# A change to a kernel

A Trainium2 kernel in raw Bass. Each change is traced through the code before it is run; then its result is given, and at the end why.

## The inputs

The reference program's inputs, by name, type and shape:

~~~text
x: float32 [16, 128, 128]
ctx_1024: float32 [16, 128, 128]
mask_BxS2_bf1: bool [16, 128]
L0_xattn_W_Q: float32 [128, 128]
L0_xattn_W_K: float32 [128, 128]
L0_xattn_W_V: float32 [128, 128]
L0_xattn_W_O: float32 [128, 128]
L0_ffn_rhs: float32 [128, 128]
L1_xattn_Wq: float32 [128, 128]
L1_xattn_bq: float32 [128]
L1_xattn_Wk: float32 [128, 128]
L1_xattn_bk: float32 [128]
L1_xattn_Wv: float32 [128, 128]
L1_xattn_bv: float32 [128]
L1_xattn_Wo: float32 [128, 128]
L1_xattn_bo: float32 [128]
L1_ffn_router_w: float32 [128, 8]
L1_ffn_w_gate: float32 [8, 128, 64]
L1_ffn_w_up: float32 [8, 128, 64]
L1_ffn_w_down: float32 [8, 64, 128]
L1_ffn_ws_gate: float32 [128, 128]
L1_ffn_ws_up: float32 [128, 128]
L1_ffn_ws_down: float32 [128, 128]
~~~

## The kernel

This version passes the check below. Parts that the changes do not touch are left out, as marked.

~~~python
from contextlib import ExitStack
import numpy as np
import concourse.bass as bass
from concourse import mybir
F32 = mybir.dt.float32
F32R = mybir.dt.float32r
BF16 = mybir.dt.bfloat16
U8 = mybir.dt.uint8
ALU = mybir.AluOpType
ACT = mybir.ActivationFunctionType
AX = mybir.AxisListType
B, S, D = 16, 128, 128
GB = 4
NG = B // GB
T = GB * S
H0, DH0 = 8, 16
H1, DH1 = 16, 8
NE, FE, FS = 8, 64, 128
NC = NE * FE // 128
NB = NC + 1
TOPK = 6
EPS = 1e-5
MAGIC = 12582912.0
INV127 = float(np.float32(1.0) / np.float32(127.0))
# ... lines 25 to 40 stand in the diff
    "A1": ["ctxT", "K0", "K1", "qT", "lnT2"],
    "C0": [f"max{u}" for u in range(0, 16, 4)] + [f"s{u}" for u in range(0, 16, 3)] + ["TO0", "T3", "G0", "G2", "G4"],
    "C1": [f"max{u}" for u in range(1, 16, 4)] + [f"s{u}" for u in range(1, 16, 3)] + ["TO1", "lg", "G1", "G3"],
    "C2": [f"max{u}" for u in range(2, 16, 4)] + [f"s{u}" for u in range(2, 16, 3)] + ["OT", "lgT", "U0", "U2", "U4"],
    "C3": [f"max{u}" for u in range(3, 16, 4)] + ["AV01", "O1p", "U1", "U3"],
    "D": ["MT", "AV23", "WtT", "W0", "W1", "W2", "W3"],
}
BANK_OF = {use: bank for bank, uses in BANK_USES.items() for use in uses}
def upto(g, use):
    uses = BANK_USES[BANK_OF[use]]
    return g * len(uses) + uses.index(use) + 1
def first_group(g):
    return isinstance(g, int) and g == 0
def wait(eng, sem, value):
    if not (isinstance(value, int) and value <= 0):
        eng.wait_ge(sem, value)
def build(nc, x_d, ctx_d, mask_d, pack_d, out_d):
    with ExitStack() as stack:
        def sb(name, shape, dt=F32):
            return stack.enter_context(nc.sbuf_tensor(name, shape, dt))
        def sem(name):
            return stack.enter_context(nc.semaphore(name))
        pack = sb("pack", [128, KEPT])
        def const(name):
            return pack[:, COL[name][0]:COL[name][1]]
# ... lines 66 to 72 stand in the diff
        guL = sb("guL", [128, 2, NB, 128], F32R)
        rhsq = sb("rhsq", [128, 128], BF16)
# ... lines 75 to 81 stand in the diff
        m8 = sb("m8", [B, S], U8)
        mf = sb("mf", [B, S])
        mcol = sb("mcol", [128, B])
        mkeep = sb("mkeep", [128, B])
        mfill = sb("mfill", [128, B])
        mtmp = sb("mtmp", [128, 3, B])
        mkeep4, mfill4 = sb("mkeep4", [128, GB]), sb("mfill4", [128, GB])
        xin, ctx = sb("xin", [128, GB, D]), sb("ctx", [128, GB, D])
        mk8 = sb("mk8", [128, GB, S], U8)
        mrow, omk, mdiag, fill = (sb(n, [128, GB, S]) for n in ("mrow", "omk", "mdiag", "fill"))
# ... lines 92 to 94 left out
        lnx = [sb(f"lnx{i}", [128, GB, D]) for i in (0, 1, 3)]
        lnx.insert(2, lnx[0])
        lnT0, ctxT, cfT = (sb(n, [128, T]) for n in ("lnT0", "ctxT", "cfT"))
        lnT2 = lnT0
        Qm0 = sb("Qm0", [128, 4, T])
        Kg0 = sb("Kg0", [128, 2, T])
        Vm0 = sb("Vm0", [128, GB, H0, 32])
        negM0 = sb("negM0", [128, S], F32R)
        E0 = [sb(f"E0_{i}", [128, H0, S]) for i in range(2)]
        hs = sb("hs", [128, 6, S])
        hsum = [sb(f"hsum{i}", [128, S]) for i in range(2)]
        hrec = [sb(f"hrec{i}", [128, S]) for i in range(2)]
        O0T = sb("O0T", [128, T])
        x1, x2, xb, x3, y3 = (sb(n, [128, GB, D]) for n in ("x1", "x2", "xb", "x3", "y3"))
        amax, lscale, lrec = (sb(n, [128, GB]) for n in ("amax", "lscale", "lrec"))
# ... lines 110 to 128 stand in the diff
        O1T = sb("O1T", [128, T])
        T3h, T3l = sb("T3h", [128, T], F32R), sb("T3l", [128, T], F32R)
        lgs = sb("lgs", [128, T])
        tk = {n: sb(f"tk_{n}", [128, GB]) for n in ("nmax", "sum", "rec")}
        tke, tkp, rank, Wt = (sb(n, [128, GB, NE]) for n in ("tke", "tkp", "rank", "Wt"))
# ... lines 134 to 145 stand in the diff
        s_mask, s_x, s_ctx, s_mk, s_out = sem("s_mask"), sem("s_x"), sem("s_ctx"), sem("s_mk"), sem("s_out")
        zeroed = sem("zeroed")
        cst = {n: sem("c_" + n) for n in ("ones", "act", "dve", "mf", "psT", "mcol", "psN", "mtmp", "masks", "rq",
                                          "psR", "psC", "cb", "wlo", "whi")}
        mk = {n: sem("mk_" + n) for n in ("row", "diag", "four", "fill")}
        ln = [{n: sem(f"ln{i}_{n}") for n in ("stats", "mv", "var", "rstd", "shift", "out")} for i in range(4)]
        scored0, m0_ready, biased0, exp0 = sem("scored0"), sem("m0_ready"), sem("biased0"), sem("exp0")
        hs_step, hsum_ready, hrec_ready, attn0, av0 = (sem(n) for n in ("hs_step", "hsum_ready", "hrec_ready", "attn0", "av0"))
# ... lines 154 to 161 stand in the diff
        wxh_ready = sem("wxh_ready")
        hid_ready, y_drained = sem("hid_ready"), sem("y_drained")
        down_done = sem("down_done")
        def flat(ap):
            return ap.rearrange("p b d -> p (b d)")
# ... lines 167 to 169 left out
        def skewed(eng, stage_a, both, stage_c):
            stage_a(0)
            with eng.Fori(1, NG - 1) as g:
                both(g)
            both(NG - 1)
            stage_c(NG - 1)
        def has_next(g):
            return not (isinstance(g, int) and g == NG - 1)
        @block.sync
        def _(sp):
            def load_x(g):
                if not first_group(g):
                    sp.wait_ge(drained["A0"], upto(g - 1, "O0p"))
                sp.dma_start(xin[:], x_d[bass.ts(g, GB)].rearrange("b t d -> t b d")).then_inc(s_x, 16)
            def load_ctx(g):
                if not first_group(g):
                    sp.wait_ge(full["A0"], upto(g - 1, "cfT"))
# ... lines 187 to 202 stand in the diff
            load_x(0)
            sp.dma_start(m8[:], mask_d).then_inc(s_mask, 16)
            at = 0
            for i, end in enumerate(SPLITS):
                sp.dma_start(pack[:, at:end], pack_d[:, at:end]).then_inc(s_pack[i], 16)
# ... lines 208 to 225 stand in the diff
            p = nc.gpsimd
# ... lines 227 to 233 stand in the diff
            def rstd(i, g):
                pool.wait_ge(ln[i]["var"], g + 1)
                p.tensor_tensor(lnrs[i][:], lnve[i][:], nhalf[:], ALU.pow).then_inc(ln[i]["rstd"], 1)
            def masks(g):
                pool.wait_ge(mk["row"], g + 1)
                wait(pool, mk["fill"], g * GB)
                p.tensor_tensor(omk[:], ones[:].unsqueeze(1).to_broadcast([128, GB, 128]), mrow[:], ALU.subtract)
                p.tensor_tensor(mdiag[:], mrow[:], ident.unsqueeze(1).to_broadcast([128, GB, 128]),
                                ALU.mult).then_inc(mk["diag"], 1)
            def headsum(g, b):
# ... lines 244 to 246 left out
                if b >= 2 or not first_group(g):
                    pool.wait_ge(hrec_ready, n - 1)
                p.tensor_tensor(hs[:, 0:4], e[:, 0:4], e[:, 4:8], ALU.add).then_inc(hs_step, 1)
                pool.wait_ge(hs_step, 2 * n + 1)
                p.tensor_tensor(hs[:, 4:6], hs[:, 0:2], hs[:, 2:4], ALU.add).then_inc(hs_step, 1)
                pool.wait_ge(hs_step, 2 * n + 2)
                p.tensor_tensor(hsum[b % 2][:], hs[:, 4], hs[:, 5], ALU.add).then_inc(hsum_ready, 1)
            def bias_residual(g):
                pool.wait_ge(x2_ready, g + 1)
                pool.wait_ge(cst["cb"], 1)
                if not first_group(g):
                    pool.wait_ge(drained["C3"], upto(g - 1, "O1p"))
                p.tensor_tensor(xb[:], x2[:], cb1[:].unsqueeze(1).to_broadcast([128, GB, D]), ALU.add).then_inc(xb_ready, 1)
            def mix(m):
                pool.wait_ge(tks["ge"], m + 1)
                tri = const("tri").rearrange("p (i j) -> p i j", i=NE).unsqueeze(1).to_broadcast([128, GB, NE, NE])
                p.tensor_tensor(gmix[:], ge[:], tri, ALU.mult).then_inc(tks["mix"], 1)
            def stage_a(g):
# ... lines 265 to 267 left out
                pool.wait_ge(s_pack[0], 16)
                pool.wait_ge(s_pack[1], 16)
                pool.wait_ge(s_pack[2], 16)
# ... lines 271 to 279 left out
            def both(g):
# ... lines 281 to 290 left out
            def stage_c(m):
                rstd(3, m)
                mix(m)
            skewed(pool, stage_a, both, stage_c)
        @block.scalar
        def _(act):
            a = nc.scalar
            def wfull(use, g):
                act.wait_ge(full[BANK_OF[use]], upto(g, use))
            def normalize(i, src, g):
                act.wait_ge(ln[i]["shift"], g + 1)
                if i == 0:
                    wait(act, full["A1"], prev(g, "lnT2"))
                elif i == 1:
                    wait(act, q_int, g)
                elif i == 2:
                    act.wait_ge(full["A0"], upto(g, "lnT0"))
                for b in range(GB):
                    ins = a.activation(lnx[i][:, b], src[:, b], ACT.Identity, bias=lnnm[i][:, b:b + 1],
                                       scale=lnrs[i][:, b:b + 1])
# ... lines 311 to 316 left out
            def a1_t(g):
                wfull("lnT0", g)
                a.copy(lnT0[:], bank["A0"]).then_inc(drained["A0"], 1)
                wfull("ctxT", g)
                a.copy(ctxT[:], bank["A1"]).then_inc(drained["A1"], 1)
            def a1_q(g):
                wfull("Q0", g)
                wait(act, biased0, GB * g)
                for j in range(4):
                    ins = a.activation(Qm0[:, j], bank["A0"], ACT.Copy, scale=mask0[:, j:j + 1])
                ins.then_inc(drained["A0"], 1)
            def a1_v(g):
                wfull("V0", g)
                wait(act, av0, GB * g)
                dst = bass.AP(tensor=Vm0[:].tensor, offset=0, ap=[[GB * H0 * 32, 128], [64, GB * 4], [48, 2], [1, DH0]])
                a.copy(dst, bank["A0"].rearrange("p (n j d) -> p n j d", j=2, d=DH0)).then_inc(drained["A0"], 1)
            def a2_exp(g, b):
                n = GB * g + b
                act.wait_ge(biased0, n + 1)
                if b >= 2 or not first_group(g):
                    act.wait_ge(av0, n - 1)
                a.activation(E0[b % 2][:].rearrange("p h q -> p (h q)"), psA[:, :], ACT.Exp, scale=0.25).then_inc(exp0, 1)
            def a3_o0(g):
                act.wait_ge(av0, GB * g + GB)
                wait(act, full["A0"], prev(g, "O0p"))
                a.copy(O0T[:], bank["O"]).then_inc(o0_drained, 1)
            def a3_ctx(g):
                wfull("cfT", g)
# ... lines 345 to 354 stand in the diff
                for b in range(GB):
                    dst = bass.AP(tensor=VS1[:].tensor, offset=b * H1 * 64,
                                  ap=[[GB * H1 * 64, 128], [4 * 64, 4], [72, 4], [1, DH1]])
                    src = bank["A0"][:, 128 * b:128 * b + 128].rearrange("p (w j d) -> p w j d", w=4, j=4)
                    ins = a.activation(dst, src, ACT.Copy, scale=mkeep4[:, b:b + 1])
                ins.then_inc(drained["A0"], 1)
            def a3_t2(g):
# ... lines 362 to 371 stand in the diff
                if u == 8:
                    act.wait_ge(av_even, 2 * m + 1)
                elif u == 12:
                    act.wait_ge(full["C3"], upto(m, "AV01"))
                a.activation(E1[u // 4 % 2][:, u % 4].rearrange("p j q -> p (j q)"), bank[BANK_OF[use]], ACT.Exp,
                             scale=SCALE1).then_inc(drained[BANK_OF[use]], 1)
            def c1_out(m, half):
                use = ("AV01", "AV23")[half]
                wfull(use, m)
                a.copy(OU[:, 2 * half:2 * half + 2].rearrange("p b w q -> p (b w q)"),
                       bank[BANK_OF[use]]).then_inc(drained[BANK_OF[use]], 1)
            def c2_oT(m):
                wfull("OT", m)
                a.copy(O1T[:], bank["C2"]).then_inc(drained["C2"], 1)
            def c2_ln(m):
                normalize(3, x3, m)
            def c2_t(m):
                wfull("T3", m)
                a.copy(T3h[:], bank["C0"]).then_inc(t3h_ready, 1)
            def c2_router(m):
                wfull("lg", m)
                a.copy(lgs[0:NE, :], bank["C1"][0:NE, :]).then_inc(drained["C1"], 1)
            def c2_exp(m):
                act.wait_ge(drained["C2"], upto(m, "lgT"))
                a.activation(tke[:], tke[:], ACT.Exp).then_inc(tks["exp"], 1)
            def c2_w(m):
                wfull("WtT", m)
                a.copy(Wx[0:NE, :], bank["D"][0:NE, :]).then_inc(wxh_ready, 1)
# ... lines 400 to 416 stand in the diff
                a1_t(g)
                a1_q(g)
                act.wait_ge(zeroed, 10)
                a1_v(g)
                for b in range(GB):
                    a2_exp(g, b)
                    if b == 0:
                        late_constants()
# ... lines 425 to 430 stand in the diff
                a3_t2(g)
                a3_q1(g)
                a1_ln(g + 1)
            def both(g):
# ... lines 435 to 444 left out
                    if b == 2:
                        c1_out(m, 0)
                c1_out(m, 1)
                a3_ctx(g)
# ... lines 449 to 454 stand in the diff
                c2_t(m)
                c2_router(m)
                c2_exp(m)
                c2_silu(m, 0)
# ... lines 459 to 466 left out
                if has_next(g):
                    a1_ln(g + 1)
            def stage_c(m):
                for u in range(16):
                    c1_exp(m, u)
                    if u == 11:
                        c1_out(m, 0)
                c1_out(m, 1)
                c2_oT(m)
                c2_ln(m)
                c2_t(m)
                c2_router(m)
                c2_exp(m)
                c2_silu(m, 0)
                c2_silu(m, 1)
                c2_w(m)
                for i in range(2, NB):
                    c2_silu(m, i)
            skewed(act, stage_a, both, stage_c)
        @block.vector
        def _(dve):
            v = nc.vector
            def wfull(use, g):
                dve.wait_ge(full[BANK_OF[use]], upto(g, use))
            def stats(i, src, g):
# ... lines 492 to 500 left out
                v.tensor_scalar(lnve[i][:], lnmv[i][:, :, 1], EPS, None, ALU.add).then_inc(ln[i]["var"], 1)
            def shift(i, g):
                dve.wait_ge(ln[i]["rstd"], g + 1)
                v.scalar_tensor_tensor(out=lnnm[i][:], in0=lnmv[i][:, :, 0], scalar=-1.0, in1=lnrs[i][:],
                                       op0=ALU.mult, op1=ALU.mult).then_inc(ln[i]["shift"], 1)
            def a1_mask(g):
                dve.wait_ge(s_mk, 16 * g + 16)
                wait(dve, mk["diag"], g)
                v.tensor_copy(mrow[:], mk8[:]).then_inc(mk["row"], 1)
            def a1_k(g):
                wfull("K0", g)
                wait(dve, biased0, GB * g)
                v.tensor_copy(Kg0[0:64, 0], bank["A1"][0:64])
                v.tensor_copy(Kg0[64:128, 1], bank["A1"][64:128]).then_inc(drained["A1"], 1)
# ... lines 515 to 518 left out
            def a2_norm(g, b):
# ... lines 520 to 526 left out
                v.tensor_tensor(e[:], e[:], hrec[b % 2][:].unsqueeze(1).to_broadcast([128, H0, S]), ALU.mult).then_inc(attn0, 1)
            def a3_fill(g):
                if not first_group(g):
                    dve.wait_ge(drained["A0"], upto(g - 1, "V1"))
                    dve.wait_ge(full["A0"], upto(g - 1, "cfT"))
# ... lines 532 to 535 left out
                for b in range(GB):
                    v.scalar_tensor_tensor(out=fill[:, b], in0=omk[:, b], scalar=mfill4[:, b:b + 1], in1=mdiag[:, b],
                                           op0=ALU.mult, op1=ALU.add).then_inc(mk["fill"], 1)
            def a3_sums(g):
                if not first_group(g):
                    dve.wait_ge(full["D"], upto(g - 1, "AV23"))
                dst = bass.AP(tensor=VS1[:].tensor, offset=32, ap=[[GB * H1 * 64, 128], [H1 * 64, GB], [256, 4], [65, 4]])
# ... lines 543 to 551 stand in the diff
            def a3_stats1(g):
                dve.wait_ge(drained["A0"], upto(g, "O0p"))
                stats(1, x1, g)
            def a3_quant(g):
                dve.wait_ge(ln[1]["out"], g + 1)
                v.tensor_reduce(amax[:], lnx[1][:], AX.X, ALU.max, apply_absolute_value=True).then_inc(q_amax, 1)
                dve.wait_ge(q_amax, g + 1)
                v.tensor_scalar(lscale[:], amax[:], 1e-12, INV127, ALU.max, ALU.mult).then_inc(q_scale, 1)
# ... lines 560 to 562 left out
                for b in range(GB):
                    ins = v.tensor_scalar(qz[:, b], lnx[1][:, b], lrec[:, b:b + 1], MAGIC, ALU.mult, ALU.add)
                ins.then_inc(q_int, 1)
            def a3_qT(g):
                wfull("qT", g)
                v.tensor_scalar(qT[:], bank["A1"], -MAGIC, None, ALU.add).then_inc(drained["A1"], 1)
            def a3_x2(g):
                wfull("qmm", g)
                for b in range(GB):
                    ins = v.scalar_tensor_tensor(out=qres[:, b], in0=bank3("A0")[:, b], scalar=lscale[:, b:b + 1],
                                                 in1=rscale[:], op0=ALU.mult, op1=ALU.mult)
                ins.then_inc(drained["A0"], 1)
                dve.wait_ge(drained["A0"], upto(g, "qmm"))
                wait(dve, xb_ready, g)
                v.tensor_tensor(x2[:], x1[:], qres[:], ALU.add).then_inc(x2_ready, 1)
# ... lines 578 to 586 stand in the diff
                v.tensor_reduce(negM1[:, 4 * u:4 * u + 4], bank[BANK_OF[use]].rearrange("p (j k) -> p j k", j=4), AX.X,
                                ALU.max, negate=True).then_inc(drained[BANK_OF[use]], 1)
            def b_mx(m):
                wfull("MT", m)
                src = bank["D"][0:64, 0:128].unsqueeze(1).to_broadcast([64, 4, 128])
                v.tensor_tensor(MX[0:64], src, maskM[0:64].unsqueeze(2).to_broadcast([64, 4, 128]),
                                ALU.mult).then_inc(drained["D"], 1)
            def c2_rec(m):
                for half in range(2):
                    use = f"TO{half}"
                    wfull(use, m)
                    ps = bank[BANK_OF[use]].rearrange("p (n c) -> p n c", n=8)
                    v.reciprocal(Rq[:, half], ps[:, :, 32:36]).then_inc(rec1, 1)
                for half in range(2):
                    use = f"TO{half}"
                    ps = bank[BANK_OF[use]].rearrange("p (n c) -> p n c", n=8)
                    dve.wait_ge(rec1, 2 * m + half + 1)
                    out = Oq[:, 2 * half:2 * half + 2].rearrange("p b (n j d) -> p (b n) j d", j=4, d=DH1)
                    v.tensor_tensor(out, ps[:, :, 0:32].rearrange("p n (j d) -> p n j d", j=4),
                                    Rq[:, half].unsqueeze(3).to_broadcast([128, 8, 4, DH1]),
                                    ALU.mult).then_inc(drained[BANK_OF[use]], 1)
            def c2_x3(m):
                wfull("O1p", m)
                dve.wait_ge(xb_ready, m + 1)
                v.tensor_tensor(x3[:], bank3("C3"), xb[:], ALU.add).then_inc(drained["C3"], 1)
                dve.wait_ge(drained["C3"], upto(m, "O1p"))
                stats(3, x3, m)
            def c2_t(m):
                dve.wait_ge(t3h_ready, m + 1)
                v.tensor_tensor(T3l[:], bank["C0"], T3h[:].bitcast(F32), ALU.subtract).then_inc(drained["C0"], 1)
# ... lines 617 to 623 left out
            def c2_topk(m):
                dve.wait_ge(tks["exp"], m + 1)
                v.tensor_reduce(tk["sum"][:], tke[:], AX.X, ALU.add).then_inc(tks["sum"], 1)
# ... lines 627 to 636 left out
            def c2_keep(m):
# ... lines 638 to 640 left out
                v.tensor_reduce(rank[:], gt[:], AX.X, ALU.add).then_inc(tks["rank"], 1)
                dve.wait_ge(tks["rank"], m + 1)
                v.scalar_tensor_tensor(out=Wt[:], in0=rank[:], scalar=TOPK - 0.5, in1=tkp[:], op0=ALU.is_lt,
                                       op1=ALU.mult).then_inc(tks["w"], 1)
            def c2_w(m):
                dve.wait_ge(wxh_ready, m + 1)
                v.tensor_tensor(Wx[32:32 + NE, :], bank["D"][0:NE, :], Wx[0:NE, :].bitcast(F32),
                                ALU.subtract).then_inc(drained["D"], 1)
            def c2_hidden(m, i):
                n = NB * m + i
                bG, bU = BANK_OF[f"G{i}"], BANK_OF[f"U{i}"]
                dve.wait_ge(drained[bG], upto(m, f"G{i}"))
                wfull(f"U{i}", m)
# ... lines 654 to 665 stand in the diff
                v.tensor_tensor(y3[:], bank3("O"), x3[:], ALU.add).then_inc(y_drained, 1)
            def setup():
                dve.wait_ge(s_mask, 16)
                v.tensor_copy(mf[:], m8[:]).then_inc(cst["mf"], 1)
                dve.wait_ge(cst["psT"], 1)
                v.tensor_copy(mcol[:], bank["C0"][:, 0:B]).then_inc(cst["mcol"], 1)
# ... lines 672 to 676 left out
                v.reciprocal(mtmp[:, 1], mtmp[:, 0]).then_inc(cst["mtmp"], 1)
                v.tensor_tensor(mkeep[:], mcol[:], mtmp[:, 2], ALU.add).then_inc(cst["masks"], 1)
                dve.wait_ge(cst["mtmp"], 3)
                v.tensor_tensor(mfill[:], mcol[:], mtmp[:, 1], ALU.mult).then_inc(cst["masks"], 1)
# ... lines 681 to 689 stand in the diff
                dve.wait_ge(cst["rq"], 2)
                v.reciprocal(rtmp[:, 2:3], rtmp[:, 1:2]).then_inc(cst["rq"], 1)
                dve.wait_ge(cst["rq"], 3)
                v.tensor_scalar(rq[:, 0], const("rhsT"), rtmp[:, 2:3], MAGIC, ALU.mult, ALU.add).then_inc(cst["rq"], 1)
                v.tensor_copy(rq[:, 1], rtmp[:, 1:2].to_broadcast([128, 128])).then_inc(cst["rq"], 1)
                v.tensor_copy(y3[:, 0], const("bv1").to_broadcast([128, 128])).then_inc(cst["rq"], 1)
                dve.wait_ge(cst["psR"], 1)
                v.tensor_scalar(rhsq[:], bank["C2"][:, 0:128], -MAGIC, None, ALU.add)
                v.tensor_copy(rscale[:], bank["C2"][:, 128:256])
                v.tensor_tensor(cb1[:], bank["C2"][:, 256:384], const("bo1"), ALU.add).then_inc(cst["cb"], 1)
            def setup3():
# ... lines 701 to 707 stand in the diff
                dve.wait_ge(s_x, 16 * g + 16)
                stats(0, xin, g)
            def stage_a(g):
                a1_stats(g)
                dve.wait_ge(s_pack[0], 16)
# ... lines 713 to 737 left out
            def both(g):
# ... lines 739 to 783 left out
            def stage_c(m):
                for u in range(16):
                    b_max(m, u)
                b_mx(m)
                c2_rec(m)
                c2_x3(m)
                shift(3, m)
                c2_t(m)
                c2_soft(m)
                c2_topk(m)
                c2_keep(m)
                c2_hidden(m, 0)
                c2_w(m)
                for i in range(1, NB):
                    c2_hidden(m, i)
                c2_out(m)
            skewed(dve, stage_a, both, stage_c)
        @block.tensor
        def _(pe):
            t = nc.tensor
            def claim(use, g):
                bk = BANK_OF[use]
                if bk in ("A0", "A1") or BANK_USES[bk].index(use) > 0:
                    wait(pe, drained[bk], upto(g, use) - 1)
                return bank[bk]
            def done(ins, use):
                ins.then_inc(full[BANK_OF[use]], 1)
            def wdrained(use, g):
                pe.wait_ge(drained[BANK_OF[use]], upto(g, use))
# ... lines 813 to 825 left out
            def a1_p(g):
                wdrained("lnT0", g)
                project("Q0", const("wq0"), lnT0[:], g)
                wdrained("ctxT", g)
# ... lines 830 to 836 left out
            def a2_scores(g, b):
                n = GB * g + b
                if b == 0:
                    pe.wait_ge(drained["A0"], upto(g, "V0"))
                    pe.wait_ge(drained["A1"], upto(g, "K0"))
                else:
                    pe.wait_ge(exp0, n)
                cols = slice(128 * b, 128 * b + 128)
# ... lines 845 to 855 left out
            def a2_av(g, b):
                n = GB * g + b
                pe.wait_ge(attn0, n + 1)
                if b == 0:
                    wait(pe, o0_drained, g)
                cols = slice(128 * b, 128 * b + 128)
# ... lines 862 to 873 left out
            def a3_k1(g):
                wdrained("cfT", g)
# ... lines 876 to 882 left out
            def a3_o0(g):
# ... lines 884 to 888 left out
                done(ins, "O0p")
# ... lines 890 to 892 left out
            def a3_qmm(g):
                wdrained("qT", g)
# ... lines 895 to 897 left out
                done(ins, "qmm")
# ... lines 899 to 901 left out
            def a3_q1(g):
                wdrained("lnT2", g)
                project("Q1", const("wq1"), lnT2[:], g)
            def b_scores(m, u):
                b, G = divmod(u, 4)
# ... lines 907 to 913 stand in the diff
                for u in (12, 13, 14, 15):
                    wdrained(f"max{u}", m)
                ps = claim("MT", m)
                done(t.transpose(ps[:, 0:128], negM1[:], ident), "MT")
            def c1_scores(m, u):
# ... lines 919 to 930 stand in the diff
                use = ("AV01", "AV23")[b // 2]
                if b == 0:
                    pe.wait_ge(ones1_ready, m + 1)
                    wdrained("V1", m)
                if b % 2 == 0:
                    claim(use, m)
                for w in range(2):
                    cols = slice(256 * (b % 2) + 128 * w, 256 * (b % 2) + 128 * w + 128)
                    for j in range(4):
                        for k in range(2):
                            G = 2 * w + k
                            ins = t.matmul(bank[BANK_OF[use]][64 * k:64 * k + 64, cols], VS1[:, b, 4 * G + j, :],
                                           E1[b % 2][:, G, j, :], start=(j == 0), stop=(j == 3), tile_position=(0, 64 * k))
                if b % 2:
                    done(ins, use)
                else:
                    ins.then_inc(av_even, 1)
            def c2_back(m, half):
                wdrained(("AV01", "AV23")[half], m)
# ... lines 950 to 954 left out
            def c2_oT(m):
                wdrained("TO0", m)
                wdrained("TO1", m)
                turn("OT", Oq, m)
            def c2_o(m):
                wdrained("OT", m)
# ... lines 961 to 972 left out
            def c2_router(m):
                wdrained("T3", m)
                ps = claim("lg", m)
                done(split_product(ps[0:NE, :], routerH[:], routerL[:]), "lg")
            def c2_lgT(m):
                wdrained("lg", m)
# ... lines 979 to 994 left out
            def c2_w(m, i):
                if i == 1:
                    wdrained("WtT", m)
                ps = claim(f"W{i - 1}", m)
                done(t.matmul(ps, selW[:, i - 1], Wx[:], start=True, stop=True), f"W{i - 1}")
            def c2_down(m, i):
                c = (i - 1) % NB
                if i == 0:
                    wdrained("U0", m)
                    pe.wait_ge(o0_drained, min(m + 2, NG) if isinstance(m, int) else m + 2)
                else:
                    wdrained(f"W{i - 1}", m)
# ... lines 1007 to 1010 left out
            def setup():
                pe.wait_ge(s_pack[0], 16)
                pe.wait_ge(cst["mf"], 1)
                t.transpose(bank["C0"][:, 0:B], mf[:], ident[0:B, 0:B]).then_inc(cst["psT"], 1)
# ... lines 1015 to 1017 left out
            def setup2():
# ... lines 1019 to 1021 left out
                t.matmul(bank["C2"][:, 256:384], y3[:, 0], const("wo1"), start=True, stop=True).then_inc(cst["psR"], 1)
            def stage_a(g):
# ... lines 1024 to 1038 left out
                pe.wait_ge(s_pack[1], 16)
# ... lines 1040 to 1053 left out
            def both(g):
# ... lines 1055 to 1107 left out
            def stage_c(m):
                for u in range(16):
                    b_scores(m, u)
                b_turn(m)
                for b in range(GB):
                    for u in range(4):
                        c1_scores(m, 4 * b + u)
                    if b > 0:
                        c1_av(m, b - 1)
                c2_back(m, 0)
                c1_av(m, GB - 1)
                c2_back(m, 1)
                c2_oT(m)
                c2_o(m)
                c2_t(m)
                c2_router(m)
                c2_gate(m, 0)
                c2_lgT(m)
                c2_gate(m, 1)
                c2_up(m, 0)
                c2_up(m, 1)
                c2_wT(m)
                c2_down(m, 0)
                for i in range(1, NB):
                    c2_blocks(m, i)
            skewed(pe, stage_a, both, stage_c)
_INS = ["x", "ctx", "mask", "pack"]
def kernel(x, ctx_1024, mask_BxS2_bf1, L0_xattn_W_Q, L0_xattn_W_K, L0_xattn_W_V, L0_xattn_W_O, L0_ffn_rhs,
# ... lines 1136 to 1141 left out
    def experts_in(w, ws):
        return np.concatenate([arr(w).transpose(1, 0, 2).reshape(D, NE * FE), arr(ws)], axis=1)
    def experts_out(w, ws):
        return np.concatenate([arr(w).reshape(NC, 128, D), arr(ws)[None]], axis=0).transpose(1, 0, 2).reshape(128, NB * D)
    p = np.arange(128)
    j4 = np.arange(4)
    e8 = np.arange(NE)
    f = np.float32
    parts = {
        "ident": np.eye(128, dtype=f),
        "wq0": arr(L0_xattn_W_Q).T, "wk0": arr(L0_xattn_W_K).T,
        "wv01": np.concatenate([arr(L0_xattn_W_V).T, arr(L1_xattn_Wv).T], axis=1),
        "mask0": (p[:, None] // DH0 % 4 == j4).astype(f), "mask1": (p[:, None] // DH1 % 4 == j4).astype(f),
        "bq1": arr(L1_xattn_bq)[:, None], "bk1": arr(L1_xattn_bk)[:, None], "bv1": arr(L1_xattn_bv)[:, None],
        "wo0": arr(L0_xattn_W_O).T, "rhsT": arr(L0_ffn_rhs).T,
        "wq1": arr(L1_xattn_Wq).T, "wk1": arr(L1_xattn_Wk).T, "wo1": arr(L1_xattn_Wo).T,
        "bo1": np.broadcast_to(arr(L1_xattn_bo), (128, D)),
        "maskM": (p[:, None] % 4 == j4).astype(f),
        "tri": np.broadcast_to((e8[None, :] < e8[:, None]).astype(f).reshape(1, NE * NE), (128, NE * NE)),
# ... lines 1161 to 1167 stand in the diff
    arrays = {
        "x": np.ascontiguousarray(arr(x)),
        "ctx": np.ascontiguousarray(arr(ctx_1024)),
        "mask": np.ascontiguousarray(arr(mask_BxS2_bf1)).view(np.uint8),
        "pack": np.ascontiguousarray(np.concatenate([parts[n] for n, _ in PACK], axis=1)),
    }
    nc = bacc.Bacc("TRN2", target_bir_lowering=False, num_devices=1)
    ins = [nc.dram_tensor("in_" + n, arrays[n].shape, mybir.dt.from_np(arrays[n].dtype), kind="ExternalInput").ap() for n in _INS]
    out = nc.dram_tensor("out", (B, S, D), F32, kind="ExternalOutput").ap()
# ... lines 1177 to 1179 left out
~~~

## The check

Each version is built for the chip and then run in the instruction-level simulator with its race detector on. The run must end, and the outputs must be finite and agree with the reference within bounds. A version can fail by a data race, a semaphore race, a deadlock, NaN or inf, wrong values, a read of memory that it has not written, or a refusal by the build. The simulator fills memory that was never written with NaN and refuses most reads of bytes that still belong to an earlier tile. The race detector takes semaphore waits and drains, with what follows from them, as order. Queue order serves between TensorE's matmuls and transposes, except in the row-tile case below; on another engine it does not order a compute instruction's write after an earlier compute instruction's read, whatever the distance. It also counts as data races, when nothing orders them, two engines on one PSUM bank and 32-partition quadrant, reads included; two matmuls from different row tiles of one tiling mode into one bank and quadrant; and two Pool instructions in which different Q7 cores both read or both write the same 16 partitions, the cores being counted from each operand's start partition. A wait on an engine's compute instruction covers its earlier compute instructions. Most reads of SBUF or PSUM bytes last written under another tensor's name are refused, padding included.

## Change 1, to the kernel above

~~~diff
--- before.py
+++ after.py
@@ -25,16 +25,16 @@
 SCALE1 = float(np.float32(1.0) / np.sqrt(np.float32(DH1)))
 PACK = [("ident", 128), ("wq0", 128), ("wk0", 128), ("wv01", 256), ("mask0", 4), ("mask1", 4),
         ("bq1", 1), ("bk1", 1), ("bv1", 1), ("wo0", 128), ("rhsT", 128), ("wq1", 128), ("wk1", 128), ("wo1", 128),
-        ("bo1", 128), ("maskM", 4), ("tri", 64),
+        ("bo1", 128), ("maskM", 4), ("tri", 64), ("rowM", GB * 4),
         ("router", 8), ("down", NB * 128),
-        ("selM", GB * 4 * 128), ("selW", NC * 128), ("gate", NB * 128), ("up", NB * 128)]
+        ("selW", NC * 128), ("gate", NB * 128), ("up", NB * 128)]
 COL = {}
 _at = 0
 for _n, _w in PACK:
     COL[_n] = (_at, _at + _w)
     _at += _w
 NPACK = _at
-KEPT = COL["selM"][0]
+KEPT = COL["selW"][0]
 SPLITS = [COL["wo0"][0], COL["router"][0], KEPT]
 BANK_USES = {
     "A0": ["lnT0", "Q0", "V0", "cfT", "O0p", "V1", "qmm", "Q1"],
@@ -66,7 +66,7 @@
         ident, mask0, mask1, maskM = const("ident"), const("mask0"), const("mask1"), const("maskM")
         down = const("down").rearrange("p (c d) -> p c d", c=NB)
         identr = sb("identr", [128, 128], F32R)
-        selM = sb("selM", [128, GB * 4, 128], F32R)
+        rowM = sb("rowM", [128, GB * 4], F32R)
         selW = sb("selW", [128, NC, 128], F32R)
         routerH, routerL = sb("routerH", [128, NE], F32R), sb("routerL", [128, NE], F32R)
         guH = sb("guH", [128, 2, NB, 128], F32R)
@@ -75,7 +75,6 @@
         rscale = sb("rscale", [128, 128])
         rq = sb("rq", [128, 2, 128])
         rtmp = sb("rtmp", [128, 4])
-        bq1m, bk1m = sb("bq1m", [128, 4]), sb("bk1m", [128, 4])
         cb1 = sb("cb1", [128, 128])
         ones = sb("ones", [128, 128])
         nhalf = sb("nhalf", [128, GB])
@@ -110,19 +109,18 @@
         qz = sb("qz", [128, GB, D])
         qT = sb("qT", [128, T], BF16)
         qres = qz
-        Qm1 = sb("Qm1", [128, 4, T])
-        Kd1 = sb("Kd1", [128, T])
-        Kg1 = sb("Kg1", [128, 4, T])
+        Kh1, Kl1, Qh1, Ql1 = (sb(n, [128, T], F32R) for n in ("Kh1", "Kl1", "Qh1", "Ql1"))
+        KS1 = sb("KS1", [96, 4, T], F32R)
+        QS1 = sb("QS1", [96, 2, 4, 4, S], F32R)
         Km1 = sb("Km1", [128, 4, T], F32R)
-        Qd1 = sb("Qd1", [128, T], F32R)
         Qg1 = sb("Qg1", [128, 4, T], F32R)
         VS1 = sb("VS1", [128, GB, H1, 64])
         negM1 = sb("negM1", [128, 128])
         pause = sb("pause", [128, 1])
         MX = sb("MX", [128, 4, S], F32R)
         E1 = [sb(f"E1_{i}", [128, 4, 4, S]) for i in range(2)]
-        raw = [e[:].rearrange("p g j q -> p (g j q)") for e in E1]
-        raw_sel, raw_gu = raw[1][:, 0:NC * 128], raw[1][:, NC * 128:(NC + 2 * NB) * 128]
+        raw = E1[1][:].rearrange("p g j q -> p (g j q)")
+        raw_sel, raw_gu = raw[:, 0:NC * 128], raw[:, NC * 128:(NC + 2 * NB) * 128]
         OU = sb("OU", [128, GB, 2, S])
         Rq = sb("Rq", [128, 2, 8, 4])
         Oq = sb("Oq", [128, GB, D])
@@ -134,12 +132,13 @@
         ge, gt, gmix = (sb(n, [128, GB, NE, NE]) for n in ("ge", "gt", "gmix"))
         Wx = sb("Wx", [128, T], F32R)
         sg = [sb(f"sg{i}", [128, T]) for i in range(2)]
-        gu = [sb(f"gu{i}", [128, T]) for i in range(2)]
         hid = [sb(f"hid{i}", [128, T]) for i in range(2)]
         psA = stack.enter_context(nc.psum_tensor("psA", [128, 1024], F32))
         bank = {"A0": psA[:, 0:512], "A1": psA[:, 512:1024]}
         for n in ("C0", "C1", "C2", "C3", "D", "O"):
             bank[n] = stack.enter_context(nc.psum_tensor("ps" + n, [128, 512], F32))[:, :]
+        k_stack, q_stack = (nc.dram_tensor(n, (3 * D, T), F32).ap() for n in ("k_stack", "q_stack"))
+        k_part, q_part = (a.rearrange("(p s) t -> s p t", s=3) for a in (k_stack, q_stack))
         full = {b: sem(f"full_{b}") for b in BANK_USES}
         drained = {b: sem(f"drained_{b}") for b in BANK_USES}
         s_pack = [sem(f"s_pack{i}") for i in range(4)]
@@ -154,8 +153,10 @@
         o0_drained = sem("o0_drained")
         q_amax, q_scale, q_rec, q_int, q_res = (sem(n) for n in ("q_amax", "q_scale", "q_rec", "q_int", "q_res"))
         x2_ready, xb_ready = sem("x2_ready"), sem("xb_ready")
-        kd1_ready, qd1_ready, kg1_dma, qg1_dma, ones1_ready = (sem(n) for n in ("kd1_ready", "qd1_ready", "kg1_dma",
-                                                                                "qg1_dma", "ones1_ready"))
+        kh1_ready, km1_ready, qh1_ready, qg1_dma, ones1_ready = (sem(n) for n in ("kh1_ready", "kl1_ready", "qh1_ready",
+                                                                                  "qg1_dma", "ones1_ready"))
+        k_written, q_written, ks1_dma = sem("k_written"), sem("q_written"), sem("ks1_dma")
+        qs1_dma = [sem(f"qs1_dma{i}") for i in range(2)]
         rec1, av_even = sem("rec1"), sem("av_even")
         t3h_ready = sem("t3h_ready")
         tks = {n: sem("tk_" + n) for n in ("max", "exp", "sum", "rec", "p", "gt", "ge", "mix", "max2", "rank", "w")}
@@ -187,16 +188,34 @@
                     sp.wait_ge(mk["row"], g)
                 sp.dma_start(ctx[:], ctx_d[bass.ts(g, GB)].rearrange("b t d -> t b d")).then_inc(s_ctx, 16)
                 sp.dma_start(mk8[:], mask_d[bass.ts(g, GB)].partition_broadcast(128)).then_inc(s_mk, 16)
-            def keys1(g):
-                sp.wait_ge(kd1_ready, g + 1)
+            def keys_out(g):
+                sp.wait_ge(kh1_ready, g + 1)
+                sp.dma_start(k_part[0], Kh1[:].bitcast(F32)).then_inc(k_written, 16)
+                sp.dma_start(k_part[2], Kh1[:].bitcast(F32)).then_inc(k_written, 16)
+                sp.wait_ge(drained["A1"], upto(g, "K1"))
+                sp.dma_start(k_part[1], Kl1[:].bitcast(F32)).then_inc(k_written, 16)
+            def keys_in(g):
+                sp.wait_ge(k_written, 48 * g + 48)
+                sp.dma_start(KS1[:].bitcast(F32), k_stack.rearrange("(w r) t -> r w t", w=4)).then_inc(ks1_dma, 16)
+            def queries_out(g):
+                sp.wait_ge(qh1_ready, g + 1)
                 for G in range(4):
                     r = slice(32 * G, 32 * G + 32)
-                    sp.dma_start(Kg1[r, G, :], Kd1[r, :]).then_inc(kg1_dma, 16)
-            def queries1(g):
-                sp.wait_ge(qd1_ready, g + 1)
-                for G in range(4):
-                    r = slice(32 * G, 32 * G + 32)
-                    sp.dma_start(Qg1[r, G, :].bitcast(F32), Qd1[r, :].bitcast(F32)).then_inc(qg1_dma, 16)
+                    sp.dma_start(Qg1[r, G, :].bitcast(F32), Qh1[r, :].bitcast(F32)).then_inc(qg1_dma, 16)
+                for part in range(2):
+                    sp.dma_start(q_part[part], Qh1[:].bitcast(F32)).then_inc(q_written, 16)
+                sp.wait_ge(drained["A0"], upto(g, "Q1"))
+                sp.dma_start(q_part[2], Ql1[:].bitcast(F32)).then_inc(q_written, 16)
+            def queries_in(g, b):
+                if b == 0:
+                    sp.wait_ge(q_written, 48 * g + 48)
+                if b >= 2:
+                    use = f"s{4 * b - 5}"
+                    sp.wait_ge(full[BANK_OF[use]], upto(g, use))
+                src = q_stack.rearrange("(w j r) t -> j r w t", w=4, j=4)
+                for j in range(4):
+                    sp.dma_start(QS1[24 * j:24 * j + 24, b % 2, :, j].bitcast(F32),
+                                 src[j][:, :, 128 * b:128 * b + 128]).then_inc(qs1_dma[b % 2], 16)
             def store(m):
                 sp.wait_ge(y_drained, m + 1)
                 sp.dma_start(out_d[bass.ts(m, GB)].rearrange("b t d -> t b d"), y3[:]).then_inc(s_out, 16)
@@ -208,18 +227,27 @@
                 at = end
                 if i == 0:
                     load_ctx(0)
-            for i, (begin, end) in enumerate(((KEPT, COL["selW"][0]), (COL["selW"][0], NPACK))):
-                sp.dma_start(raw[i][:, 0:end - begin], pack_d[:, begin:end]).then_inc(s_pack[3], 16)
+            sp.dma_start(raw[:, 0:NPACK - KEPT], pack_d[:, KEPT:]).then_inc(s_pack[3], 16)
             def stage_a(g):
-                keys1(g)
+                keys_out(g)
                 if has_next(g):
                     load_ctx(g + 1)
+                keys_in(g)
+                if has_next(g):
                     load_x(g + 1)
-                queries1(g)
+                queries_out(g)
+                queries_in(g, 0)
+                queries_in(g, 1)
             def both(g):
+                queries_in(g - 1, 2)
+                queries_in(g - 1, 3)
                 stage_a(g)
                 store(g - 1)
-            skewed(sp, stage_a, both, store)
+            def stage_c(m):
+                queries_in(m, 2)
+                queries_in(m, 3)
+                store(m)
+            skewed(sp, stage_a, both, stage_c)
             sp.wait_ge(s_out, 16 * NG + 1)
         @block.gpsimd
         def _(pool):
@@ -227,7 +255,7 @@
             p.memset(nhalf[:], -0.5).then_inc(zeroed, 1)
             def zeros():
                 p.memset(ones[:], 1.0).then_inc(cst["ones"], 1)
-                for t in (Kg0, Vm0, VS1, Kg1, Qg1, MX, Wx, negM1, lgs):
+                for t in (Kg0, Vm0, VS1, negM1, MX, lgs, Wx, Qg1, QS1):
                     a = t[:]
                     p.memset(a.bitcast(F32) if a.dtype == F32R else a, 0.0).then_inc(zeroed, 1)
                 p.memset(y3[:], 0.0).then_inc(s_out, 1)
@@ -345,10 +373,13 @@
                 wait(act, full["A1"], prev(g, "K1"))
                 a.copy(cfT[:], bank["A0"]).then_inc(drained["A0"], 1)
             def a3_k1(g):
-                act.wait_ge(kd1_ready, g + 1)
+                wfull("K1", g)
+                wait(act, k_written, 48 * g)
+                a.activation(Kh1[:], bank["A1"], ACT.Identity, bias=const("bk1")).then_inc(kh1_ready, 1)
+            def a3_km(g):
+                act.wait_ge(kh1_ready, g + 1)
                 for j in range(4):
-                    ins = a.activation(Km1[:, j], bank["A1"], ACT.Identity, bias=bk1m[:, j:j + 1], scale=mask1[:, j:j + 1])
-                ins.then_inc(drained["A1"], 1)
+                    a.activation(Km1[:, j], Kh1[:].bitcast(F32), ACT.Copy, scale=mask1[:, j:j + 1]).then_inc(km1_ready, 1)
             def a3_v1(g):
                 wfull("V1", g)
                 act.wait_ge(mk["four"], g + 1)
@@ -362,10 +393,10 @@
                 wfull("lnT2", g)
                 a.copy(lnT2[:], bank["A1"]).then_inc(drained["A1"], 1)
             def a3_q1(g):
-                act.wait_ge(qd1_ready, g + 1)
-                for j in range(4):
-                    ins = a.activation(Qm1[:, j], bank["A0"], ACT.Identity, bias=bq1m[:, j:j + 1], scale=mask1[:, j:j + 1])
-                ins.then_inc(drained["A0"], 1)
+                wfull("Q1", g)
+                wait(act, q_written, 48 * g)
+                wait(act, qg1_dma, 64 * g)
+                a.activation(Qh1[:], bank["A0"], ACT.Identity, bias=const("bq1")).then_inc(qh1_ready, 1)
             def c1_exp(m, u):
                 use = f"s{u}"
                 wfull(use, m)
@@ -400,17 +431,18 @@
             def c2_silu(m, i):
                 wfull(f"G{i}", m)
                 if i >= 2:
-                    act.wait_ge(drained[BANK_OF[f"U{i - 2}"]], upto(m, f"U{i - 2}"))
+                    last = "U0" if i == 2 else f"W{i - 3}"
+                    act.wait_ge(drained[BANK_OF[last]], upto(m, last))
                 a.activation(sg[i % 2][:], bank[BANK_OF[f"G{i}"]], ACT.Silu).then_inc(drained[BANK_OF[f"G{i}"]], 1)
             act.wait_ge(s_pack[0], 16)
             a.copy(identr[:], ident).then_inc(cst["act"], 1)
             def late_constants():
                 act.wait_ge(s_pack[1], 16)
                 act.wait_ge(s_pack[2], 16)
-                act.wait_ge(s_pack[3], 32)
+                act.wait_ge(s_pack[3], 16)
                 a.copy(routerH[:], const("router"))
                 a.copy(guH[:].rearrange("p k c f -> p (k c f)"), raw_gu)
-                a.copy(selM[:].rearrange("p u k -> p (u k)"), raw[0])
+                a.copy(rowM[:], const("rowM"))
                 a.copy(selW[:].rearrange("p c k -> p (c k)"), raw_sel).then_inc(cst["whi"], 1)
             def stage_a(g):
                 a1_ln(g)
@@ -425,6 +457,7 @@
                 a3_ctx(g)
                 a3_o0(g)
                 a3_k1(g)
+                a3_km(g)
                 a3_v1(g)
                 normalize(1, x1, g)
                 normalize(2, x2, g)
@@ -449,6 +482,7 @@
                 a3_o0(g)
                 c2_oT(m)
                 a3_k1(g)
+                a3_km(g)
                 a3_v1(g)
                 c2_ln(m)
                 normalize(1, x1, g)
@@ -543,9 +577,10 @@
                 src = mkeep4[:].unsqueeze(2).unsqueeze(3).to_broadcast([128, GB, 4, 4])
                 v.tensor_copy(dst, src).then_inc(ones1_ready, 1)
             def a3_k1(g):
-                wfull("K1", g)
-                wait(dve, kg1_dma, 64 * g)
-                v.tensor_scalar(Kd1[:], bank["A1"], const("bk1"), None, ALU.add).then_inc(kd1_ready, 1)
+                dve.wait_ge(kh1_ready, g + 1)
+                wait(dve, k_written, 48 * g)
+                v.scalar_tensor_tensor(out=Kl1[:], in0=bank["A1"], scalar=const("bk1"), in1=Kh1[:].bitcast(F32),
+                                       op0=ALU.add, op1=ALU.subtract).then_inc(drained["A1"], 1)
             def a3_x1(g):
                 wfull("O0p", g)
                 v.tensor_tensor(x1[:], bank3("A0"), xin[:], ALU.add).then_inc(drained["A0"], 1)
@@ -578,9 +613,10 @@
                 dve.wait_ge(x2_ready, g + 1)
                 stats(2, x2, g)
             def a3_q1(g):
-                wfull("Q1", g)
-                wait(dve, qg1_dma, 64 * g)
-                v.tensor_scalar(Qd1[:], bank["A0"], const("bq1"), None, ALU.add).then_inc(qd1_ready, 1)
+                dve.wait_ge(qh1_ready, g + 1)
+                wait(dve, q_written, 48 * g)
+                v.scalar_tensor_tensor(out=Ql1[:], in0=bank["A0"], scalar=const("bq1"), in1=Qh1[:].bitcast(F32),
+                                       op0=ALU.add, op1=ALU.subtract).then_inc(drained["A0"], 1)
             def b_max(m, u):
                 use = f"max{u}"
                 wfull(use, m)
@@ -654,12 +690,12 @@
                 if i == 0:
                     v.tensor_tensor(hid[0][:], sg[0][:], bank[bU], ALU.mult).then_inc(drained[bU], 1)
                     return
-                v.tensor_tensor(gu[i % 2][:], sg[i % 2][:], bank[bU], ALU.mult).then_inc(drained[bU], 1)
+                v.tensor_tensor(sg[i % 2][:], sg[i % 2][:], bank[bU], ALU.mult).then_inc(drained[bU], 1)
                 wfull(f"W{i - 1}", m)
                 dve.wait_ge(drained[bU], upto(m, f"U{i}"))
                 if i >= 2:
                     dve.wait_ge(down_done, n - 1)
-                v.tensor_tensor(hid[i % 2][:], gu[i % 2][:], bank["D"], ALU.mult).then_inc(drained["D"], 1)
+                v.tensor_tensor(hid[i % 2][:], sg[i % 2][:], bank["D"], ALU.mult).then_inc(drained["D"], 1)
             def c2_out(m):
                 dve.wait_ge(down_done, NB * m + NB)
                 dve.wait_ge(s_out, 16 * m + 1)
@@ -681,9 +717,6 @@
                 dve.wait_ge(cst["masks"], 2)
             def setup2():
                 dve.wait_ge(s_pack[1], 16)
-                for j in range(4):
-                    v.tensor_tensor(bq1m[:, j:j + 1], mask1[:, j:j + 1], const("bq1"), ALU.mult)
-                    v.tensor_tensor(bk1m[:, j:j + 1], mask1[:, j:j + 1], const("bk1"), ALU.mult)
                 v.tensor_reduce(rtmp[:, 0:1], const("rhsT"), AX.X, ALU.max, apply_absolute_value=True).then_inc(cst["rq"], 1)
                 dve.wait_ge(cst["rq"], 1)
                 v.tensor_scalar(rtmp[:, 1:2], rtmp[:, 0:1], 1e-12, INV127, ALU.max, ALU.mult).then_inc(cst["rq"], 1)
@@ -701,7 +734,7 @@
                 dve.wait_ge(s_pack[2], 16)
                 dve.wait_ge(cst["whi"], 1)
                 v.tensor_tensor(routerL[:], const("router"), routerH[:].bitcast(F32), ALU.subtract)
-                dve.wait_ge(s_pack[3], 32)
+                dve.wait_ge(s_pack[3], 16)
                 v.tensor_tensor(guL[:].rearrange("p k c f -> p (k c f)"), raw_gu,
                                 guH[:].rearrange("p k c f -> p (k c f)").bitcast(F32), ALU.subtract).then_inc(cst["wlo"], 1)
             def a1_stats(g):
@@ -907,7 +940,7 @@
                 cols = slice(128 * b, 128 * b + 128)
                 if u == 0:
                     pe.wait_ge(qg1_dma, 64 * m + 64)
-                    wdrained("K1", m)
+                    pe.wait_ge(km1_ready, 4 * m + 4)
                 ps = claim(f"max{u}", m)
                 done(t.matmul(ps, Qg1[:, G, cols], Km1[:, :, cols], start=True, stop=True), f"max{u}")
             def b_turn(m):
@@ -919,12 +952,13 @@
                 b, G = divmod(u, 4)
                 cols = slice(128 * b, 128 * b + 128)
                 if u == 0:
-                    pe.wait_ge(kg1_dma, 64 * m + 64)
-                    wdrained("Q1", m)
+                    pe.wait_ge(ks1_dma, 16 * m + 16)
                     wdrained("MT", m)
+                if G == 0:
+                    pe.wait_ge(qs1_dma[b % 2], 128 * m + 64 * (b // 2) + 64)
                 ps = claim(f"s{u}", m)
-                t.matmul(ps, Kg1[:, G, cols], Qm1[:, :, cols], start=True, stop=False)
-                done(t.matmul(ps, selM[:, u], MX[:].rearrange("p j q -> p (j q)"), start=False, stop=True), f"s{u}")
+                t.matmul(ps, KS1[:, G, cols], QS1[:, b % 2, G].rearrange("r j q -> r (j q)"), start=True, stop=False)
+                done(t.matmul(ps, rowM[:, u:u + 1].to_broadcast([128, 128]), MX[:].rearrange("p j q -> p (j q)"), start=False, stop=True), f"s{u}")
             def c1_av(m, b):
                 for u in range(4 * b + 1, 4 * b + 4):
                     wdrained(f"s{u}", m)
@@ -1161,7 +1195,7 @@
         "router": arr(L1_ffn_router_w),
         "gate": experts_in(L1_ffn_w_gate, L1_ffn_ws_gate), "up": experts_in(L1_ffn_w_up, L1_ffn_ws_up),
         "down": experts_out(L1_ffn_w_down, L1_ffn_ws_down),
-        "selM": np.repeat((p[:, None] // 4 == np.arange(4 * GB)).astype(f)[:, :, None], 128, axis=2).reshape(128, -1),
+        "rowM": (p[:, None] // 4 == np.arange(4 * GB)).astype(f),
         "selW": ((p[:, None, None] % 32 == 2 * np.arange(NC)[None, :, None] + (p // FE)[None, None, :])
                  & (p[:, None, None] < 64)).astype(f).reshape(128, -1),
     }
~~~

### Trace

1. Hunks in order.
- PACK gains `rowM` (16 columns) and loses `selM`; `KEPT` now ends at `selW`.
- `selM` becomes `rowM` [128,16] F32R; `bq1m` and `bk1m` go.
- `Qm1`, `Kd1`, `Kg1`, `Qd1` give way to `Kh1`, `Kl1`, `Qh1`, `Ql1`, `KS1` [96,4,512], `QS1` [96,2,4,4,128]; `raw` is `E1[1]` only.
- `gu` goes; DRAM `k_stack` and `q_stack` are (384,512), with three interleaved parts.
- New semaphores: `kh1_ready`, `km1_ready`, `qh1_ready`, `k_written`, `q_written`, `ks1_dma`, `qs1_dma[0..1]`.
- SP: `keys_out`, `keys_in`, `queries_out`, `queries_in`; one raw DMA; new stage order.
- Pool: new zero list.
- ACT: `a3_k1` writes `Kh1`, `a3_km` writes `Km1`, `a3_q1` writes `Qh1`; `c2_silu` wait changed; `s_pack[3]` target 16.
- DVE: `Kl1`, `Ql1`; `sg` multiplied in place.
- PE: new waits and new score operands. Host: `rowM`.

2. Space. Removed KiB per partition: `selM` 8, `Qm1` 8, `Kd1` 2, `Kg1` 8, `Qd1` 2, `gu` 4, total 32. Added: 4×2 + `KS1` 8 + `QS1` 16 = 32, plus 128 B for `rowM` in two places, less 32 B. Growth is under 100 B. `raw` takes (4+10)×128 = 1792 columns of 2048, and one DMA gives 16, matching both new waits.

3. Layout. `k_part[s]` puts feature p on row 3p+s. `keys_in` with w=4 gives `KS1[r,G]` = row 96G+r, feature 32G+r//3, part r%3. For queries, row 96w+24j+r goes to partition 24j+r, slot w, column block j, which is the same feature and part as `KS1` partition 24j+r. K parts are (h,l,h) and Q parts (h,h,l), giving hh+lh+hl. Off-diagonal blocks of `QS1` stay zero from the memset. Both matmul operands span 96 partitions from 0 and N = 512, one bank. The F32R tensors are viewed as F32 in every DMA, so no cast lands on an SP queue.

4. Zeroing. The list still has 9 tensors, plus `nhalf`, so `act.wait_ge(zeroed, 10)` still holds. Is the `QS1` DMA ordered after its memset? `queries_in(0,0)` follows `q_written`≥48, after `qh1_ready`, raised by ACT's `a3_q1(0)`, which comes after the `zeroed` wait. Closed. `KS1` is written whole by DMA.

5. Bank A1, use K1. ACT waits `full`, reads the bank, raises `kh1_ready`; DVE waits `kh1_ready` g+1, reads, raises `drained["A1"]` once. The engines take turns on the bank, and the count per group is unchanged. A0/Q1 mirrors this with `qh1_ready`.

6. Rewrite of `Kh1`/`Kl1` in group g. DMA readers are covered by `k_written`≥48g on both engines. DVE's earlier read of `Kh1`(g-1) is covered through `drained["A1"]`, the claims and `full["A1"]`. ACT's own reads in `a3_km(g-1)` are covered for g≥1 by ACT's waits on score banks of group g-1, which follow PE's `km1_ready` wait.

7. DRAM and `KS1`, `Km1` reuse. `k_stack` rewrite in g: `kh1_ready` g+1 comes after ACT's `c1_exp(g-1,·)`, behind PE's `ks1_dma`≥16g. In `both`, `c1_out(m, 1)` (full D at AV23, after all 16 scores) precedes `a3_k1(g)`, so `KS1`, `Km1` and slots 0 and 1 of `QS1` have been read by then. `q_stack` rewrite follows `qh1_ready` g+1, after PE waited on `qs1_dma` for b=2,3. `Qg1` follows the same chain. The position of `a3_q1` in `both` is left out.

8. `qs1_dma`. Each b adds 64 to slot b%2: slot 0 reads 64, 128 in m=0, then 192, 256; the formula 128m+64(b//2)+64 gives the same. b=2 waits on s3 full and b=3 on s7 full, the last readers of each slot. The b=2 DMAs are issued after PE passed the 64 wait, so no other increments can meet it. SP order: `queries_in(g-1,2/3)` need only scores of g-1 with b=0,1, whose loads are already issued, so no cycle arises.

9. `k_written`, `q_written`, `qg1_dma`. Waits fall at full multiples. Could group g's increments meet DVE's `wait(dve, k_written, 48 * g)`? DVE first waits `kh1_ready` g+1, which ACT raised after its own wait on 48g, so the value was already reached by group g-1 alone. `q_written` closes the same way, and ACT waits `qg1_dma` 64g before `qh1_ready`.

10. `km1_ready`. `a3_km` adds 1 per activation, 4 per group; PE waits 4m+4: 4, 8, 12, 16. The name string "kl1_ready" is unique. The wait on `kh1_ready` orders ACT's read after its own write. Group m+1's increments come after `c1_out(m,1)`, later than PE's wait.

11. In-place `sg`. DVE reads `sg[i%2]` last in the `hid` product, which raises `drained["D"]` at W{i-1}; for i=0 it is the U0 drain. `c2_silu` i=2 waits U0, i=3 waits W0 (reader of i=1), i=4 waits W1 (reader of i=2). Across groups: `sg[0]` last read at i=4 (W3) and `sg[1]` at i=3 (W2) of m-1, with no wait in silu for i<2. ACT's `wfull("AV23", m)` follows PE's claim of D, which waits `drained["D"]` up to MT(m), a later DVE instruction than W3(m-1). That closes it. The read after the in-place write has `dve.wait_ge(drained[bU], upto(m, f"U{i}"))`. No deadlock: W0's drain needs G1, U1 and W0, and PE's claim of G3 needs silu 1 only; the `c2_blocks` order is left out, but W{i-3} lies two blocks back.

12. Removed waits. PE loses `wdrained("K1")` and `wdrained("Q1")`; the chains `ks1_dma`←`k_written`←`drained["A1"]` and `qs1_dma`←`q_written`←`drained["A0"]` replace them. `const("bk1")` and `const("bq1")` lie in split 0, which ACT waits for first. `rowM` lies in split 1, waited in `late_constants`, and its copy precedes the `whi` increment. PE's path to `whi` runs through ACT's later increments such as `km1_ready`.

13. New operand forms. `rowM[:, u:u + 1].to_broadcast([128, 128])` is a stationary operand with column step 0; the Trainium skill page "TensorE: Matmul & The Clock Gate" gives fast weight load a step range from -1023 to 1024 and excludes fp32, which does not rule out step 0. Whether the build accepts a step-0 float32r stationary, or a float32r matmul fed by DMA through an F32 view with 96 rows, the Trainium skill does not say; the data in `KS1` and `QS1` were rounded when written to `Kh1`, `Kl1`, `Qh1`, `Ql1`. A 96-row and a 128-row matmul both start at row 0 on one bank, so they are not different row tiles.

14. Weighing. No race, miscount or cycle follows from the printed lines, and the arithmetic matches the three-term split. The riskiest new access is the overwrite of `QS1` slot 0 by `queries_in(g, 2)`, closed by `sp.wait_ge(full[BANK_OF[use]], upto(g, use))` at s3. The residual risk is a build refusal of step 13's operands or a small space overflow. The forecast is a pass.

Verdict before the run: it passes the check (chance of passing: 66 in 100).

### Result

The version passed the check.

## Why change 1 passed

A near version failed with a data race:

~~~text
PsumBankConflict: PSUM bank conflict (core 0): DVE READ(psA) and the earlier Activation READ(psA) both use PSUM bank 1, partitions 0-31, and nothing orders them: the earlier instruction is Activation instruction #26 and engine DVE is only synchronized with Activation instructions through #23.
Prior Instruction I-505 : ACT Activation out=[dt.float32r@Km1_set+1024:[[2048, 128], [1, 512]]] in=[dt.float32@psA_set+512:[[1024, 128], [1, 512]], dt.float32@bk1m_set+2:[[4, 128], [1, 1]], dt.float32@pack_set+646:[[2151, 128], [1, 1]], 0] func=ActivationFunctionType.Identity 
[cut]
~~~

From that version to this one (the hunks that bear on the fault; 9 others are left out):

~~~diff
--- before.py
+++ after.py
@@ -383,9 +377,8 @@
                 wait(act, k_written, 48 * g)
                 a.activation(Kh1[:], bank["A1"], ACT.Identity, bias=const("bk1")).then_inc(kh1_ready, 1)
+            def a3_km(g):
+                act.wait_ge(kh1_ready, g + 1)
                 for j in range(4):
-                    if j == 3:
-                        act.wait_ge(kl1_ready, g + 1)
-                    ins = a.activation(Km1[:, j], bank["A1"], ACT.Identity, bias=bk1m[:, j:j + 1], scale=mask1[:, j:j + 1])
-                ins.then_inc(drained["A1"], 1)
+                    a.activation(Km1[:, j], Kh1[:].bitcast(F32), ACT.Copy, scale=mask1[:, j:j + 1]).then_inc(km1_ready, 1)
             def a3_v1(g):
                 wfull("V1", g)
@@ -586,5 +581,5 @@
                 wait(dve, k_written, 48 * g)
                 v.scalar_tensor_tensor(out=Kl1[:], in0=bank["A1"], scalar=const("bk1"), in1=Kh1[:].bitcast(F32),
-                                       op0=ALU.add, op1=ALU.subtract).then_inc(kl1_ready, 1)
+                                       op0=ALU.add, op1=ALU.subtract).then_inc(drained["A1"], 1)
             def a3_x1(g):
                 wfull("O0p", g)
~~~

The place most exposed is bank `A1` at use `K1`, which both ACT and DVE read, in an order the change reverses. The deciding rule is the check's, and the Trainium skill page "PSUM — Partial Sum Buffer" states it too: two engines on one bank and 32-partition quadrant collide, reads against reads included.

In this version ACT reads the bank once, in `a.activation(Kh1[:], bank["A1"], ...).then_inc(kh1_ready, 1)`, and DVE's `Kl1` instruction stands behind `dve.wait_ge(kh1_ready, g + 1)`. `a3_km` builds `Km1` from `Kh1[:].bitcast(F32)` in SBUF, so ACT does not touch the bank again, and DVE alone raises `drained["A1"]`.

The near version kept four `Km1[:, j]` activations on `bank["A1"]` after the `kh1_ready` increment and waited on `kl1_ready` only `if j == 3`. The reads for j = 0, 1, 2 were unordered with DVE's read. The message fits: I-505 writes `Km1_set+1024`, which is j = 2 (2 × 512), reads `psA_set+512`, bank 1, and is Activation #26 while DVE is synchronized through #23, three back, likely the `Kh1` write. The DVE instruction is cut from the message; it is likely the `Kl1` one.

The original kernel also read this bank for `Km1`, protected by `act.wait_ge(kd1_ready, g + 1)` before all four reads. The simulator pass says nothing of a chip run (not run).

The trace in hindsight. Step 5 decided it, with step 10 for `Km1` read from `Kh1`. Step 11 holds: G3 follows `G1` in C1, so PE's claim of G3 needs silu 1 only. Step 12 is false on one point: `wdrained("K1", m)` stood in `b_scores` to order the read of `Km1`, and what replaces it is `pe.wait_ge(km1_ready, 4 * m + 4)` of step 10, not the `ks1_dma` chain, which PE waits on only later, in `c1_scores`. Step 14 ranked the `QS1` overwrite riskiest; the near run points at bank `A1`. The pass settles the doubts of steps 2 and 13: space fits, and the build accepts the step-0 `rowM` operand and the 96-row float32r operands. Steps 7 (place of `a3_q1` in `both`) and 11 (`c2_blocks` order) leaned partly on left-out lines; step 13 left the build open.

To carry over. When a change gives a PSUM bank a second reading engine, list every read of that bank by each engine and check that semaphore waits, with what follows from them, order each read by one engine against each read by the other. Later copies on the first engine are safe from a conflict on that bank if they read the SBUF copy instead of the bank, behind a wait for the write of that copy, as `a3_km` has on `kh1_ready`; the next rewrite of that copy must also be ordered after these reads, as in step 6.
